# A change to a kernel

A Trainium2 kernel in raw Bass. Each change is traced through the code before it is run; then its result is given, and at the end why.

## The inputs

From the reference program:

~~~python
kernel_name = 'mk_gnn_resnorm_d1_gnn_r32_179265'
_drawn_inputs = setup_inputs
def setup_inputs(seed: int=0):
    np.random.seed(seed)
    _w = jnp.asarray
    def _rec_inputs():
        import jax
        import jax.numpy as jnp
        _gk = jax.random.key(seed)
        x = -0.0003713 + 1 * jax.random.normal(jax.random.fold_in(_gk, 1), (3125, 128), jnp.float32)
        src = jax.random.randint(jax.random.fold_in(_gk, 2), (50000,), 0, 3125, jnp.int32)
        dst = jax.random.randint(jax.random.fold_in(_gk, 3), (50000,), 0, 3125, jnp.int32)
        _o = jnp.argsort(dst, stable=True)
        src = src[_o]
        dst = dst[_o]
        return (x, src, dst)
    x, src, dst = _rec_inputs()
    def _L0_gnn_setup():
        import jax, jax.numpy as jnp
        import numpy as np
        N_NODES = 3125
        N_EDGES = 18750
        H = 128
        NUM_STEPS = 5
        key = jax.random.key(seed)
        ks = jax.random.split(key, 8)
        s = 0.05
        return {'x': jax.random.normal(ks[0], (N_NODES, H), dtype=jnp.float32), 'edge_index': jax.random.randint(ks[1], (2, N_EDGES), 0, N_NODES, dtype=jnp.int64), 'W_msg': jax.random.normal(ks[2], (H, H), dtype=jnp.float32) * s, 'b_msg': jax.random.normal(ks[3], (H,), dtype=jnp.float32) * s, 'W_ih': jax.random.normal(ks[4], (3 * H, H), dtype=jnp.float32) * s, 'W_hh': jax.random.normal(ks[5], (3 * H, H), dtype=jnp.float32) * s, 'b_ih': jax.random.normal(ks[6], (3 * H,), dtype=jnp.float32) * s, 'b_hh': jax.random.normal(ks[7], (3 * H,), dtype=jnp.float32) * s}
    _L0_gnn_all = _L0_gnn_setup()
    _L0_gnn_in = {k: v for k, v in _L0_gnn_all.items() if k in ('W_msg', 'b_msg', 'W_ih', 'W_hh', 'b_ih', 'b_hh')}
    del _L0_gnn_all
    return {'x': x, 'src': src, 'dst': dst, 'L0_gnn_W_msg': _L0_gnn_in['W_msg'], 'L0_gnn_b_msg': _L0_gnn_in['b_msg'], 'L0_gnn_W_ih': _L0_gnn_in['W_ih'], 'L0_gnn_W_hh': _L0_gnn_in['W_hh'], 'L0_gnn_b_ih': _L0_gnn_in['b_ih'], 'L0_gnn_b_hh': _L0_gnn_in['b_hh']}
def setup_inputs(seed=0):
    import zlib
    import numpy as np
    out = dict(_drawn_inputs(seed))
    spreads = {}
    factors = {}
    for name, (base, spread) in spreads.items():
        noise = np.random.default_rng([zlib.crc32(name.encode()), seed]).standard_normal(out[name].shape)
        drawn = base * np.exp(spread * noise) if base else spread * noise
        out[name] = jnp.asarray(drawn.astype(out[name].dtype))
    for name, factor in factors.items():
        out[name] = (out[name] * factor).astype(out[name].dtype)
    return out
~~~

## The kernel

This version passes the check below. Parts that the changes do not touch are left out, as marked.

~~~python
from contextlib import ExitStack
import concourse.bass as bass
from concourse import mybir
ALU = mybir.AluOpType
ACT = mybir.ActivationFunctionType
F32 = mybir.dt.float32
F32R = mybir.dt.float32r
BF16 = mybir.dt.bfloat16
I32 = mybir.dt.int32
U8 = mybir.dt.uint8
P = 128
H = 128
STEPS = 5
EPS = 1e-5
ROUND = 1.5 * 2.0 ** 23
GROUP = 16
RANGES = P // GROUP
PLANES = 3
WIN = 320
HALF = 64
REPEAT = 128
BANKS = 8
BANK = 512
COLS = 5
KEYS = 6
HIGH, LOW = 6, 22
DUP = 2
LEGS = 7
HOTS = 3
# ... lines 30 to 33 left out
LOG_256 = 5.545177444479562
R_BANK, Z_BANK, IN_BANK, HN_BANK = 0, 1, 2, 7
AGG_BANKS = (4, 5)
# ... lines 37 to 49 stand in the diff
GATES_AT_END = 4
BY_ACT = (2, 5, 8, 11)
def gnn_kernel(nc, x, src, dst, w_msg, b_msg, w_ih, w_hh, b_ih, b_hh, out):
    N = x.shape[0]
    E = src.shape[0]
    KT = -(-N // P)
    GT = P // GROUP
# ... lines 57 to 59 left out
    PT = GT // 2
    FULL_PAIRS = (KT - 1) * PT
    PAIRS = KT * PT
    NP = (KT - 1) * P + KLAST
    LW = NP // LEGS
    CW = -(-NP // (PLANES * RANGES * 4)) * 4
    WORDS = RANGES * CW
    WIDE = (LEGS - 1) * LW
    DR = 125
    DW = E // DR
    UNITS = -(-KT // 2)
    PIECES = UNITS
    FB = NP // BANKS
    SIDES = 2
# ... lines 74 to 77 left out
    with ExitStack() as ctx:
        def sb(name, shape, dt):
            return ctx.enter_context(nc.sbuf_tensor(name, shape, dt))
        def sem(name):
            return ctx.enter_context(nc.semaphore(name))
# ... lines 83 to 95 left out
            def next(self, name, shape, dt):
                size = 2 if dt == BF16 else 4
                for n in shape[1:]:
                    size *= n
                tensor = at(name, shape, dt, self.offset)
                self.offset += lines(size)
                return tensor
        kept = Row(0)
# ... lines 104 to 123 left out
        highT = counting.next("highT", [P, PAIRS * COLS, DUP], BF16)
        lowT = counting.next("lowT", [P, PAIRS * COLS, DUP], BF16)
        valT = counting.next("valT", [P, PAIRS * COLS, DUP], BF16)
# ... lines 127 to 138 left out
        first = apart.next("first", [P, NP], F32)
# ... lines 140 to 146 left out
        assert closing.offset <= AT_FIRST + NP * 4
        prep = Row(KT * WORDS * 4 - 40 * 1024)
# ... lines 149 to 155 stand in the diff
        plane = prep.next("plane", [P, SIDES, WIN], F32)
        word = prep.next("word", [P, SIDES, WIN], F32)
        whole_plane = prep.next("whole_plane", [P, SIDES, WIN], I32)
        line = prep.next("line", [P, SIDES, WIN], I32)
        rng = prep.next("rng", [P, SIDES, WIN], I32)
        low = prep.next("low", [P, SIDES, WIN], F32)
# ... lines 162 to 175 left out
        hT = sb("hT", [P, NP], F32)
        ident = sb("ident", [P, P], F32)
        wT = sb("wT", [P, 7, P], F32)
        bmsg = sb("bmsg", [P, H], F32)
        small = sb("small", [P, 40], F32)
        assert arena is not None
        PS = ctx.enter_context(nc.psum_tensor("PS", [P, BANKS, BANK], F32))
        bih = small[:, 0:3]
        bhh = small[:, 3:6]
        brz = small[:, 6:8]
        ones = small[:, 8:9]
        minus = small[:, 9:10]
        eps = small[:, 10:11]
# ... lines 189 to 202 stand in the diff
        pair_place = small[0:PAIRS, 32:33]
        flag = small[0:1, 33:34].bitcast(I32)
        def span(flat, b):
            return flat[:, b * LW:(b + 1) * LW]
        def segments(lo, hi):
            found = []
            while lo < hi:
                a, w = divmod(lo, WORDS)
                n = min(hi - lo, WORDS - w)
                found.append((a, w, w + n, lo))
                lo += n
            return found
        def width(u):
# ... lines 216 to 227 stand in the diff
        slots_made, slots_turned, slots_kept = sem("slots_made"), sem("slots_turned"), sem("slots_kept")
        distance_made, matched_made, repeats_made, matched_summed, flag_set = (
            sem(n) for n in ("distance_made", "matched_made", "repeats_made", "matched_summed", "flag_set"))
        w_turned, w_kept, x_turned, x_kept = (sem(n) for n in ("w_turned", "w_kept", "x_turned", "x_kept"))
        hots_ready, counted, count_kept = sem("hots_ready"), sem("counted"), sem("count_kept")
        stored = [sem("stored0"), sem("stored1")]
        stored_too = [sem("stored_too0"), sem("stored_too1")]
        spread_made, spread_used, late_made, late_used = (
            sem(n) for n in ("spread_made", "spread_used", "late_made", "late_used"))
        first_made, kept_by_act, kept_by_dve = (sem(n) for n in ("first_made", "kept_by_act", "kept_by_dve"))
        h_ready, msg_made, msg32_ready, high_ready, parts_ready = (
            sem(n) for n in ("h_ready", "msg_made", "msg32_ready", "high_ready", "parts_ready"))
        made_by_pool, made_by_act, ring_used = sem("made_by_pool"), sem("made_by_act"), sem("ring_used")
# ... lines 241 to 248 left out
        gs_index, gs_edges_in, gs_hot, gs_used, gs_summed, gs_agg_kept = (
            sem(n) for n in ("gs_index", "gs_edges_in", "gs_hot", "gs_used", "gs_summed", "gs_agg_kept"))
        gs_gates_made, gs_rz_ready, gs_half, gs_pre_ready, gs_cand_ready, gs_d_made, gs_zd_made = (
            sem(n) for n in ("gs_gates_made", "gs_rz_ready", "gs_half", "gs_pre_ready", "gs_cand_ready", "gs_d_made",
# ... lines 253 to 255 left out
        dst_2d = dst.rearrange("(a b) -> a b", b=DW)
        src_2d = src.rearrange("(a b) -> a b", b=DW)
        def by_tile(nodes, tiles, a, z):
            return nodes[a * P:z * P, :].rearrange("(k p) h -> p k h", p=P), tiles[:, a:z, :]
        def last_tile(nodes, tiles):
            return nodes[(KT - 1) * P:N, :], tiles[0:TAIL, KT - 1, :]
# ... lines 262 to 267 stand in the diff
            row = side * P // 2 + q * GROUP
            return (A[row:row + GROUP, k, :].rearrange("c (r w) -> c r w", r=RANGES),
# ... lines 270 to 274 left out
        SPREADS = tuple(segments(0, WIDE))
# ... lines 276 to 327 left out
        def msg_bank(t, i):
            return (MSG_BANKS_FIRST if t == 0 else MSG_BANKS)[(t * UNITS + i) % 2]
# ... lines 330 to 347 stand in the diff
                for p in range(PAIRS):
                    k, q = divmod(p, PT)
                    sp.wait_ge(count_kept, p + 1)
                    for side in range(1 if q in STORED_TOO else 2):
                        to, data = placing(p, side)
                        sp.dma_start(to, data).then_inc(stored[k % 2], 16)
            with sp.Else():
                sp.dma_start(g_dst[0:DR, :], dst_2d).then_inc(gs_src_in, 16)
                sp.dma_start(g_src[0:DR, :], src_2d).then_inc(gs_src_in, 16)
                with sp.Fori(0, STEPS) as t:
                    sp.wait_ge(gs_msg_kept, t * MU + (MU + 1))
                    nodes, tiles = by_tile(messages, g_msg, 0, KT - 1)
                    sp.dma_start(nodes, tiles).then_inc(gs_msg_stored, 16)
# ... lines 361 to 370 left out
        def _(pool):
# ... lines 372 to 378 left out
            nc.gpsimd.memset(ident[:, :], 0.0).then_inc(zeroed, 1)
            pool.wait_ge(zeroed, 1)
            nc.gpsimd.affine_select(out=ident[:, :], in_=ident[:, :], compare_op=ALU.not_equal, fill=1.0,
                                    base=0, pattern=[[-1, P]], channel_multiplier=1).then_inc(consts_made, 1)
            nc.gpsimd.memset(y[:, KT - 1, :], 0.0).then_inc(tail_zeroed, 1)
            nc.gpsimd.memset(minus, -1.0)
# ... lines 385 to 395 stand in the diff
            nc.gpsimd.iota(iota_low, pattern=[[1, LOW]], base=0, channel_multiplier=0,
# ... lines 397 to 405 stand in the diff
            pool.wait_ge(flag_set, 1)
            fast = pool.value_load(flag, min_val=0, max_val=1)
            with pool.If(fast == 1):
                for p in range(PAIRS):
                    if p % PT in STORED_TOO:
                        pool.wait_ge(count_kept, p + 1)
                        nc.gpsimd.dma_start(*placing(p, 1)).then_inc(stored_too[p // PT % 2], 16)
                pool.wait_ge(first_made, LEGS)
                for at_piece in SEQUENCE:
# ... lines 415 to 418 left out
                    for to, data in expansions(at_piece):
                        last = nc.gpsimd.tensor_copy(to, data)
                    last.then_inc(made_by_pool, 1)
            with pool.Else():
# ... lines 423 to 429 left out
                with pool.Fori(0, STEPS) as t:
                    pool.wait_ge(gs_msg_stored, t * 32 + (32 + 16))
                    hold_wait(t * (DW + 1) + 1)
                    with pool.Fori(0, DW) as e:
                        pool.wait_ge(gs_index, t * DW + (e + 1))
                        hold_wait(t * (DW + 1) + (e + 2))
                        nc.gpsimd.indirect_dma_start(
                            out=g_edge[0:DR, :], out_offset=None, in_=messages,
                            in_offset=bass.IndirectOffsetOnAxis(ap=g_index[0:DR, :], axis=0)).then_inc(gs_edges_in, 16)
                pool.wait_ge(gs_edges_in, 16 * DW * STEPS)
        @block.tensor
        def _(pe):
            def message(t, u):
# ... lines 443 to 445 left out
                else:
                    pe.wait_ge(x_kept, u // 2 + 1)
                if n_before >= 2:
                    pe.wait_ge(msg32_ready, n_before - 1)
                for k in range(2 * u, 2 * u + width(u)):
                    for side in range(2 if k == KT - 1 else 1):
                        n = rows(k)
                        mm = pe.matmul(PS[side * n:(side + 1) * n, msg_bank(t, u), k % 2 * H:(k % 2 + 1) * H],
                                       hT[:, k * P:k * P + n], wT[:, 6, :], start=True, stop=True)
# ... lines 455 to 465 stand in the diff
                for n, k in enumerate(QUADS[g]):
                    mm = pe.transpose(PS[0:rows(k), MSG_BANKS[g % 2], n * P:(n + 1) * P],
                                      hT[:, k * P:k * P + rows(k)], ident[:, :])
                mm.then_inc(out_turned, 1)
            pe.wait_ge(consts_made, 1)
            pe.wait_ge(below_made, 1)
# ... lines 472 to 486 stand in the diff
                if i == PLANE_AT:
# ... lines 488 to 495 stand in the diff
                    mm = pe.transpose(PS[:, bank, c * PAIRS:(c + 1) * PAIRS], edges, ident[0:PAIRS, 0:PAIRS])
                mm.then_inc(slots_turned, 1)
            pe.wait_ge(x_kept, 3)
            pe.wait_ge(matched_made, 1)
            pe.wait_ge(repeats_made, 1)
            pe.matmul(PS[0:1, SUM_BANK, 0:1], matched, ones[0:PAIRS, :], start=True, stop=False)
# ... lines 502 to 508 stand in the diff
                def count(p):
                    if p >= 2:
                        pe.wait_ge(count_kept, p - 1)
                    pe.wait_ge(hots_ready, p + 1)
                    for side in sides(p):
                        for n, c in enumerate(COLS_OF[side]):
                            mm = pe.matmul(PS[:, COUNT_BANKS[p % 2], side * CW:(side + 1) * CW],
                                           hot_key[:, p % HOTS, :, 3 * side + n], hot_row[:, p % HOTS, c, :],
                                           start=(n == 0), stop=(n == 2))
                    mm.then_inc(counted, 1)
                def both_parts(k, bank, moving):
                    last = 1 if k == KT - 1 else 2
                    for part in range(last):
                        mm = pe.matmul(PS[:, bank, 0:LW], parts[:, k, part, :], moving, start=(k == 0 and part == 0),
# ... lines 523 to 530 left out
                    return both_parts(k, j, spread[:, k % 2, j * LW:(j + 1) * LW])
                def last_leg(k):
                    pe.wait_ge(late_made, k + 1)
# ... lines 534 to 543 stand in the diff
                to_do = ITEMS[items_until(PAIRS):]
                whole = [(k, j) for k, j in to_do if k == KT - 2]
                for k, j in to_do:
# ... lines 547 to 556 left out
                def gates(t, b, units=()):
# ... lines 558 to 572 left out
                    for g, bank in enumerate((R_BANK, Z_BANK)):
                        mm = pe.matmul(PS[:, bank, 0:LW], wT[:, g, :], gb, start=False, stop=True)
# ... lines 575 to 583 left out
                def product(t, b, e):
                    at_piece = (t, b, e)
                    pe.wait_ge(*MADE[at_piece])
                    for k in range(2 * e, 2 * e + width(e)):
                        last = 1 if k == KT - 1 else 2
                        for part in range(last):
                            mm = pe.matmul(PS[:, AGG_BANKS[(t * LEGS + b) % 2], 0:LW], parts[:, k, part, :],
# ... lines 591 to 593 left out
                def step(t):
                    last = t == STEPS - 1
# ... lines 596 to 619 left out
                for t in range(1, STEPS):
                    step(t)
# ... lines 622 to 630 stand in the diff
                    pe.wait_ge(h_ready, t * BANKS + BANKS)
                    for u in range(MU):
                        pe.wait_ge(gs_msg_kept, t * MU + (u + 1))
                        for k in range(4 * u, min(4 * u + 4, KT)):
                            n = rows(k)
                            mm = pe.matmul(PS[0:n, 0, (k % 4) * H:(k % 4 + 1) * H], hT[:, k * P:k * P + n], wT[:, 6, :],
                                           start=True, stop=True)
                        mm.then_inc(gs_msg_made, 1)
# ... lines 639 to 641 left out
                    with pe.Fori(0, DW) as e:
                        pe.wait_ge(gs_edges_in, t * (16 * DW) + e * 16 + 16)
                        pe.wait_ge(gs_hot, t * DW + (e + 1))
                        for r in range(BANKS):
                            mm = pe.matmul(PS[:, r, 0:FB], g_edge[0:DR, :], g_hot[0:DR, r * FB:(r + 1) * FB],
                                           start=False, stop=False, skip_group_check=True)
                        mm.then_inc(gs_used, 1)
                    for r in range(BANKS):
                        mm = pe.matmul(PS[:, r, 0:FB], g_zero, g_iota[:, 0:FB], start=False, stop=True,
                                       skip_group_check=True)
                    mm.then_inc(gs_summed, 1)
                    pe.wait_ge(gs_agg_kept, t + 1)
                    for b in range(BANKS):
                        hb, gb = hT[:, b * FB:(b + 1) * FB], g_agg[:, b * FB:(b + 1) * FB]
                        pe.wait_ge(h_ready, t * BANKS + (BANKS + b))
                        for g in range(2):
                            pe.matmul(PS[:, 2 + g, 0:FB], wT[:, 3 + g, :], hb, start=True, stop=False)
                            pe.matmul(PS[:, 2 + g, 0:FB], wT[:, g, :], gb, start=False, stop=True)
                        pe.matmul(PS[:, 4, 0:FB], wT[:, 5, :], hb, start=True, stop=True)
                        pe.matmul(PS[:, 5, 0:FB], wT[:, 2, :], gb, start=True, stop=True).then_inc(gs_gates_made, 1)
                pe.wait_ge(h_ready, STEPS * BANKS + BANKS)
                for g in range(LEGS):
# ... lines 664 to 685 stand in the diff
                    nc.scalar.activation(parts[:, 2 * u:2 * u + 2, 0, :], msg32(t, u), ACT.Copy).then_inc(high_ready, 1)
                else:
                    nc.scalar.activation(parts[0:KLAST, KT - 1, 0, :], msg32(t, u)[0:KLAST, 0, :], ACT.Copy)
                    nc.scalar.activation(parts[KLAST:P, KT - 1, 1, :], msg32(t, u)[KLAST:P, 0, :],
                                         ACT.Copy).then_inc(high_ready, 1)
            def deviation(groups):
                for g in groups:
                    a, z = QUADS[g][0], QUADS[g][-1] + 1
                    act.wait_ge(quad_made, g + 1)
                    if z == KT:
# ... lines 696 to 702 stand in the diff
            act.wait_ge(planes_made, 1)
# ... lines 704 to 722 stand in the diff
            act.wait_ge(keys_zeroed, 1)
            act.wait_ge(slots_turned, KEY_AT + 1)
            nc.scalar.activation(keyT[:, :, 0:2], turned(KEY_BANKS[0])[:, :, 0:2], ACT.Copy)
            nc.scalar.activation(keyT[0:HALF, :, 2], turned(KEY_BANKS[0])[0:HALF, :, 2], ACT.Copy).then_inc(slots_kept, 1)
            act.wait_ge(flag_set, 1)
            fast = act.value_load(flag, min_val=0, max_val=1)
            with act.If(fast == 1):
                def keep_count(p):
# ... lines 731 to 736 left out
                    nc.scalar.activation(stage[:, p % STAGED, 0:n, :],
                                         PS[:, COUNT_BANKS[p % 2], 0:n * CW].rearrange("p (s w) -> p s w", s=n),
                                         ACT.Copy).then_inc(count_kept, 1)
                def spread_bytes(k, i):
                    a, w, z, lo = SPREADS[i]
# ... lines 742 to 744 left out
                        if k >= 2:
                            act.wait_ge(spread_used, (LEGS - 1) * (k - 1))
# ... lines 747 to 754 stand in the diff
                        spread_bytes(k, i)
                for k, i in CASTS[casts_until(PAIRS):]:
                    spread_bytes(k, i)
                for bank in (0, 2, 3, 5):
                    act.wait_ge(first_made, bank + 1)
                    nc.scalar.activation(first[:, bank * LW:(bank + 1) * LW], PS[:, bank, 0:LW], ACT.Copy).then_inc(kept_by_act, 1)
                def keep_agg(t, b):
# ... lines 762 to 765 left out
                    nc.scalar.activation(agg[b % 2], PS[:, AGG_BANKS[(t * LEGS + b) % 2], 0:LW], ACT.Copy).then_inc(agg_kept, 1)
# ... lines 767 to 781 left out
                def expand(t, b, e):
# ... lines 783 to 785 left out
                    for to, data in expansions(at_piece):
                        last = nc.scalar.activation(to, data, ACT.Copy)
# ... lines 788 to 835 left out
                keep_agg(t, b)
                sigmoids(t, b)
# ... lines 838 to 845 stand in the diff
                    last = nc.scalar.activation(g_agg.rearrange("p (r c) -> p r c", r=BANKS), PS[:, :, 0:FB], ACT.Copy)
                    last.then_inc(gs_agg_kept, 1)
                    for b in range(BANKS):
                        act.wait_ge(gs_gates_made, t * BANKS + (b + 1))
                        nc.scalar.activation(gate_r[:, 0:FB], PS[:, 2, 0:FB], ACT.Sigmoid, bias=brz[:, 0:1])
                        nc.scalar.activation(gate_z[0][:, 0:FB], PS[:, 3, 0:FB], ACT.Sigmoid, bias=brz[:, 1:2]).then_inc(gs_rz_ready, 1)
                        act.wait_ge(gs_pre_ready, t * BANKS + (b + 1))
                        nc.scalar.activation(cand[:, 0:FB], pre_n[:, 0:FB], ACT.Tanh, bias=bih[:, 2:3]).then_inc(gs_cand_ready, 1)
# ... lines 854 to 859 left out
        def _(dve):
            order = [0]
            def link(ins):
                order[0] += 1
                ins.then_inc(prep_chain, 1)
                dve.wait_ge(prep_chain, order[0])
# ... lines 866 to 890 left out
            def statistics(g):
# ... lines 892 to 901 left out
                for k in QUADS[g]:
                    last = nc.vector.bn_stats(stats[0:rows(k), k, :], y[0:rows(k), k, :])
                last.then_inc(stats_made, 1)
                dve.wait_ge(stats_made, g + 1)
                for k in QUADS[g]:
                    last = nc.vector.bn_aggr(mv[0:rows(k), k, :], stats[0:rows(k), k, :])
                last.then_inc(quad_made, 1)
            def norm(groups):
                for g in groups:
# ... lines 911 to 916 left out
                    dve.wait_ge(rstd_made, g + 1)
                    for k in QUADS[g]:
# ... lines 919 to 945 stand in the diff
            dve.wait_ge(src_in, 32)
            nc.vector.tensor_scalar(planes, nodes, -(WORDS - 1) / 2, 1.0 / WORDS, ALU.add, ALU.mult).then_inc(planes_made, 1)
            dve.wait_ge(planes_made, 1)
            link(nc.vector.scalar_tensor_tensor(out=words, in0=planes, scalar=-float(WORDS), in1=nodes, op0=ALU.mult, op1=ALU.add))
            link(nc.vector.tensor_scalar(all_lines, words, -(LOW - 1) / 2, 1.0 / LOW, ALU.add, ALU.mult))
            nc.vector.scalar_tensor_tensor(out=low[0:PAIRS, :, :], in0=all_lines, scalar=-float(LOW), in1=words,
                                           op0=ALU.mult, op1=ALU.add).then_inc(slots_made, 1)
            link(nc.vector.tensor_scalar(ranges, all_lines, -(HIGH - 1) / 2, 1.0 / HIGH, ALU.add, ALU.mult))
            nc.vector.scalar_tensor_tensor(out=high[0:PAIRS, :, :], in0=ranges, scalar=-float(HIGH), in1=all_lines,
                                           op0=ALU.mult, op1=ALU.add).then_inc(slots_made, 1)
            dve.wait_ge(win_dst_in, 32)
# ... lines 957 to 961 left out
            for s in range(SIDES):
                last = nc.vector.scalar_tensor_tensor(out=word[0:PAIRS, s, 0:WIN - REPEAT], in0=win_dst[0:PAIRS, s, REPEAT:WIN],
# ... lines 964 to 968 left out
            def high_and_low(k):
# ... lines 970 to 973 left out
                nc.vector.tensor_tensor(hot_low[:, k % 2, :, :].rearrange("p n (b d) -> p n b d", d=DUP),
                                        iota_low.rearrange("p (b d) -> p b d", d=DUP).unsqueeze(1).to_broadcast([P, PT * COLS, LOW // DUP, DUP]),
                                        lowT[:, pairs_of(k), :].unsqueeze(2).to_broadcast([P, PT * COLS, LOW // DUP, DUP]),
                                        ALU.is_equal).then_inc(factors_made, 1)
            def high_times_value(k):
                dve.wait_ge(factors_made, 3 * k + 1)
# ... lines 980 to 985 stand in the diff
            nc.vector.tensor_copy(keyT[:, :, 4:6], turned[:, :, 3:5])
            nc.vector.tensor_copy(keyT[HALF:P, :, 3], turned[HALF:P, :, 2]).then_inc(keys_kept, 1)
            dve.wait_ge(lines_made, 1)
            dve.wait_ge(slots_kept, HIGH_AT + 1)
# ... lines 990 to 994 left out
            dve.wait_ge(slots_kept, KEY_AT + 1)
# ... lines 996 to 998 left out
            with dve.If(fast == 1):
                def one_hots(p):
                    k, q = divmod(p, PT)
                    n = COLS if p < FULL_PAIRS else len(COLS_OF[0])
                    if p >= HOTS:
                        dve.wait_ge(counted, p - HOTS + 1)
# ... lines 1005 to 1008 left out
                    highs = hot_high[:, k % 2, q * COLS:q * COLS + n, :, :]
                    lows = hot_low[:, k % 2, q * COLS:q * COLS + n, :].rearrange("p c (b d) -> p c b d", d=DUP)
                    nc.vector.tensor_tensor(
# ... lines 1012 to 1017 stand in the diff
                        high_times_value(k + 1)
                for p in range(PAIRS):
                    one_hots(p)
                    if 1 <= p < 1 + UNITS - SOONER:
                        message(0, SOONER + p - 1)
# ... lines 1023 to 1025 left out
                for k in range(KT):
# ... lines 1027 to 1030 left out
                    a, w, z, lo = segments(WIDE, NP)[0]
# ... lines 1032 to 1161 left out
~~~

## The check

Each version is built for the chip and then run in the instruction-level simulator with its race detector on. The run must end, and the outputs must be finite and agree with the reference within bounds. A version can fail by a data race, a semaphore race, a deadlock, NaN or inf, wrong values, a read of memory that it has not written, or a refusal by the build. The simulator fills memory that was never written with NaN and refuses most reads of bytes that still belong to an earlier tile.

## Change 1, to the kernel above

~~~diff
--- before.py
+++ after.py
@@ -37,13 +37,17 @@
 MSG_BANKS = (3, 6)
 COUNT_BANKS = (6, 7)
 LATE_BANK = 6
-W_BANKS = (6, 5)
-X_BANKS = (3, 2)
-SLOT_BANKS = (0, 1, 7)
-KEY_BANKS = (6, 0)
+W_MSG_BANK, W_BANK = 5, 3
+X_BANKS = (3, 2, 3, 3, 3, 3, 3)
+SLOT_BANKS = (0, 1, 2)
+KEY_BANKS = (6, 7)
 MSG_BANKS_FIRST = (4, 5)
 ROWS_BANK, SUM_BANK = 0, 3
-SOONER = 4
+ROW_BANKS = (1, 7)
+SOONER = 6
+X_SOONER = 3
+TILES_SOONER = 4
+REST_AT, W_AT = 1, 4
 SPREAD_AT, USE_AT = 7, 9
 STORED_TOO = (0, 3)
 GATES_AT = 6
@@ -149,7 +153,9 @@
         w_raw = prep.next("w_raw", [P, 7, P], F32)
         thr_row = prep.next("thr_row", [P, SIDES, PAIRS], F32)
         below = prep.next("below", [P, SIDES, PAIRS], F32)
-        row_of = prep.next("row_of", [P, SIDES, DW], I32)
+        at_row = prep.next("at_row", [P, SIDES, PAIRS], F32R)
+        edges_dst = prep.next("edges_dst", [P, DW], I32)
+        edges_dst_r = prep.next("edges_dst_r", [P, DW], F32R)
         before_too = prep.next("before_too", [P, DW], F32)
         win_src = prep.next("win_src", [P, SIDES, WIN], I32)
         win_dst = prep.next("win_dst", [P, SIDES, WIN], I32)
@@ -189,14 +195,12 @@
         key_mid = small[:, 11:12]
         key_far = small[:, 12:13]
         thr = small[0:PAIRS, 13:15]
-        row_f = small[0:PAIRS, 15:17]
         before = small[0:PAIRS, 17:19]
         start_f = small[0:PAIRS, 19:21]
         matched = small[0:PAIRS, 21:22]
         repeats = small[0:PAIRS, 22:24]
-        first_dst_f = small[0:DR, 24:25]
-        first_dst = small[0:DR, 25:26].bitcast(I32)
-        row_i = small[0:PAIRS, 26:28].bitcast(I32)
+        ends_f = small[0:DR, 24:26]
+        ends = small[:, 26:28].bitcast(I32)
         start_i = small[0:PAIRS, 28:30].bitcast(I32)
         pair_no = small[0:PAIRS, 30:31].bitcast(I32)
         pair_tile = small[0:PAIRS, 31:32].bitcast(I32)
@@ -216,12 +220,14 @@
             return min(2, KT - 2 * u)
         def tiles_of(u):
             return slice(2 * u, 2 * u + width(u))
-        dst_in, w_in, b_in, x_in = sem("dst_in"), sem("w_in"), sem("b_in"), [sem("x_in0"), sem("x_in1")]
+        b_in, x_in = sem("b_in"), [sem("x_in0"), sem("x_in1")]
+        ends_in, edges_in, w_msg_in, w_in = sem("ends_in"), sem("edges_in"), sem("w_msg_in"), sem("w_in")
         tail_zeroed, zeroed, consts_made, keys_zeroed, lines_made = (
             sem(n) for n in ("tail_zeroed", "zeroed", "consts_made", "keys_zeroed", "lines_made"))
         prep_chain = sem("prep_chain")
-        below_made, rows_counted, rows_set, rows_in, starts_set = (
-            sem(n) for n in ("below_made", "rows_counted", "rows_set", "rows_in", "starts_set"))
+        below_made, at_row_made, rows_counted, edges_kept, rows_picked, starts_set = (
+            sem(n) for n in ("below_made", "at_row_made", "rows_counted", "edges_kept", "rows_picked", "starts_set"))
+        slots_kept_too, w_msg_turned, w_msg_kept = sem("slots_kept_too"), sem("w_msg_turned"), sem("w_msg_kept")
         src_in, win_dst_in = sem("src_in"), sem("win_dst_in")
         planes_made, planes_kept, keys_kept, factors_made = (
             sem(n) for n in ("planes_made", "planes_kept", "keys_kept", "factors_made"))
@@ -262,6 +268,7 @@
         COLS_OF = ((0, 1, 2), (2, 3, 4))
         def sides(p):
             return range(2 if p < FULL_PAIRS else 1)
+        W_PARTS = (range(0, 4), range(4, 6))
         PLANE_AT, LOW_AT, HIGH_AT, KEY_AT = range(4)
         def placing(p, side):
             k, q = divmod(p, PT)
@@ -330,18 +337,21 @@
         block = ctx.enter_context(nc.Block())
         @block.sync
         def _(sp):
-            with nc.allow_non_contiguous_dma(reason="the first edge of each row, 125 numbers"):
-                sp.dma_start(first_dst, dst_2d[:, 0:1]).then_inc(dst_in, 16)
+            with nc.allow_non_contiguous_dma(reason="the last edge of each row, 125 numbers"):
+                sp.dma_start(ends[0:DR, 0:1], dst_2d[:, DW - 1:DW]).then_inc(ends_in, 16)
+            sp.dma_start(edges_dst[0:DR, :], dst_2d).then_inc(edges_in, 16)
             for a, z in ((0, 6), (6, 12)):
                 nodes, tiles = by_tile(x, y, a, z)
                 sp.dma_start(tiles, nodes).then_inc(x_in[0], 16)
-            sp.wait_ge(rows_in, 32)
+            sp.wait_ge(win_dst_in, 32)
             for a, z in ((12, 18), (18, KT - 1)):
                 nodes, tiles = by_tile(x, y, a, z)
                 sp.dma_start(tiles, nodes).then_inc(x_in[1], 16)
             sp.wait_ge(tail_zeroed, 1)
             nodes, tile = last_tile(x, y)
             sp.dma_start(tile, nodes).then_inc(x_in[1], 16)
+            sp.dma_start(w_raw[:, 0:3, :], w_ih.rearrange("(g p) h -> p g h", p=P)).then_inc(w_in, 16)
+            sp.dma_start(w_raw[:, 3:6, :], w_hh.rearrange("(g p) h -> p g h", p=P)).then_inc(w_in, 16)
             sp.wait_ge(flag_set, 1)
             fast = sp.value_load(flag, min_val=0, max_val=1)
             with sp.If(fast == 1):
@@ -385,11 +395,6 @@
             nc.gpsimd.memset(eps, EPS)
             nc.gpsimd.memset(key_mid, -(P + 1) / 2)
             nc.gpsimd.memset(key_far, P / 2).then_inc(consts_made, 1)
-            pool.wait_ge(rows_set, 1)
-            for s in range(SIDES):
-                nc.gpsimd.indirect_dma_start(
-                    out=row_of[0:PAIRS, s, :], out_offset=None, in_=dst_2d,
-                    in_offset=bass.IndirectOffsetOnAxis(ap=row_i[:, s:s + 1], axis=0)).then_inc(rows_in, 16)
             nc.gpsimd.memset(keyT[:, :, :], 0.0).then_inc(keys_zeroed, 1)
             nc.gpsimd.iota(iota_high.rearrange("p a d -> p (a d)"), pattern=[[1, HIGH], [0, DUP]], base=0,
                            channel_multiplier=0, allow_small_or_imprecise_dtypes=True)
@@ -397,9 +402,9 @@
                            allow_small_or_imprecise_dtypes=True)
             nc.gpsimd.iota(iota_key.rearrange("p m c -> p (m c)"), pattern=[[1, P], [0, KEYS]], base=1,
                            channel_multiplier=0, allow_small_or_imprecise_dtypes=True).then_inc(lines_made, 1)
-            pool.wait_ge(starts_set, 1)
             for data, to, landed_in in ((src_2d, win_src, src_in), (dst_2d, win_dst, win_dst_in)):
                 for s in range(SIDES):
+                    pool.wait_ge(starts_set, s + 1)
                     nc.gpsimd.indirect_dma_start(
                         out=to[0:PAIRS, s, :], out_offset=None, in_=data,
                         in_offset=bass.IndirectOffsetOnAxis(ap=start_i[:, s:s + 1], axis=1)).then_inc(landed_in, 16)
@@ -455,11 +460,19 @@
                 mm.then_inc(msg_made, 1)
             def turn_nodes(i):
                 if i >= 2:
-                    pe.wait_ge(x_kept, i - 1)
+                    pe.wait_ge(x_kept, i - 1 if i < X_SOONER else i)
                 for k in range(4 * i, min(4 * i + 4, KT)):
                     n = rows(k)
-                    mm = pe.transpose(PS[:, X_BANKS[i % 2], (k % 4) * P:(k % 4) * P + n], y[0:n, k, :], ident[0:n, 0:n])
+                    mm = pe.transpose(PS[:, X_BANKS[i], (k % 4) * P:(k % 4) * P + n], y[0:n, k, :], ident[0:n, 0:n])
                 mm.then_inc(x_turned, 1)
+            def turn_weights(i):
+                pe.wait_ge(w_in, 32)
+                pe.wait_ge(x_kept, -(-KT // 4))
+                if i:
+                    pe.wait_ge(w_kept, i)
+                for n, g in enumerate(W_PARTS[i]):
+                    mm = pe.transpose(PS[:, W_BANK, n * P:(n + 1) * P], w_raw[:, g, :], ident[:, :])
+                mm.then_inc(w_turned, 1)
             def turn_back(g):
                 if g >= 2:
                     pe.wait_ge(y_made, g - 1)
@@ -472,15 +485,18 @@
             for s in range(SIDES):
                 mm = pe.matmul(PS[0:PAIRS, ROWS_BANK, s:s + 1], below[0:DR, s, 0:PAIRS], ones[0:DR, :], start=True, stop=True)
             mm.then_inc(rows_counted, 1)
+            pe.wait_ge(edges_kept, 1)
+            pe.wait_ge(at_row_made, 1)
+            for s in range(SIDES):
+                pe.matmul(PS[0:PAIRS, ROW_BANKS[s], 0:DW], at_row[0:DR, s, 0:PAIRS], edges_dst_r[0:DR, :],
+                          start=True, stop=True).then_inc(rows_picked, 1)
             pe.wait_ge(consts_made, 3)
-            pe.wait_ge(w_in, 48)
-            for g in range(7):
-                mm = pe.transpose(PS[:, W_BANKS[g // 4], (g % 4) * P:(g % 4 + 1) * P], w_raw[:, g, :], ident[:, :])
-            mm.then_inc(w_turned, 1)
+            pe.wait_ge(w_msg_in, 16)
+            pe.transpose(PS[:, W_MSG_BANK, 0:P], w_raw[:, 6, :], ident[:, :]).then_inc(w_msg_turned, 1)
             pe.wait_ge(x_in[0], 32)
-            for i in range(3):
+            for i in range(X_SOONER):
                 turn_nodes(i)
-            pe.wait_ge(w_kept, 1)
+            pe.wait_ge(w_msg_kept, 1)
             for u in range(SOONER):
                 message(0, u)
             for i, slots in enumerate((plane, low, high, key)):
@@ -488,8 +504,6 @@
                     pe.wait_ge(planes_kept, 1)
                 else:
                     pe.wait_ge(slots_made, i)
-                if i == KEY_AT:
-                    pe.wait_ge(slots_kept, PLANE_AT + 1)
                 for bank, c in (tuple((SLOT_BANKS[i], c) for c in range(COLS)) if i < KEY_AT else
                                 tuple((KEY_BANKS[side], c) for side in range(SIDES) for c in COLS_OF[side])):
                     edges = slots[0:PAIRS, :, :].rearrange("p s w -> p (s w)")[:, c * P:(c + 1) * P]
@@ -502,7 +516,6 @@
             for s in range(SIDES):
                 mm = pe.matmul(PS[0:1, SUM_BANK, 0:1], repeats[:, s:s + 1], minus[0:PAIRS, :], start=False, stop=(s == 1))
             mm.then_inc(matched_summed, 1)
-            pe.wait_ge(x_in[1], 48)
             pe.wait_ge(flag_set, 1)
             fast = pe.value_load(flag, min_val=0, max_val=1)
             with pe.If(fast == 1):
@@ -534,10 +547,17 @@
                     return both_parts(k, LATE_BANK, late[:, k % LATE, :])
                 for p in range(PAIRS):
                     count(p)
-                    if 3 + p < -(-KT // 4):
-                        turn_nodes(3 + p)
+                    if p == 0:
+                        pe.wait_ge(x_in[1], 48)
+                    if X_SOONER + p < -(-KT // 4):
+                        turn_nodes(X_SOONER + p)
+                    if W_AT <= p < W_AT + len(W_PARTS):
+                        turn_weights(p - W_AT)
                     if SOONER + p < UNITS:
                         message(0, SOONER + p)
+                    if p == USE_AT:
+                        pe.wait_ge(slots_kept_too, 3)
+                        pe.wait_ge(w_kept, len(W_PARTS))
                     for k, j in ITEMS[items_until(p):items_until(p + 1)]:
                         wide(k, j).then_inc(spread_used, 1)
                 pe.wait_ge(count_kept, PAIRS)
@@ -622,9 +642,12 @@
                 pe.wait_ge(h_ready, STEPS * LEGS)
                 turn_back(LEGS - 1)
             with pe.Else():
-                for i in range(3, -(-KT // 4)):
+                pe.wait_ge(x_in[1], 48)
+                for i in range(X_SOONER, -(-KT // 4)):
                     turn_nodes(i)
-                pe.wait_ge(x_kept, -(-KT // 4))
+                for i in range(len(W_PARTS)):
+                    turn_weights(i)
+                pe.wait_ge(w_kept, len(W_PARTS))
                 pe.wait_ge(gs_consts, 1)
                 pe.wait_ge(h_ready, BANKS)
                 with pe.Fori(0, STEPS) as t:
@@ -664,22 +687,27 @@
                     turn_back(g)
         @block.scalar
         def _(act):
-            act.dma_start(w_raw[:, 6, :], w_msg).then_inc(w_in, 16)
-            act.dma_start(w_raw[:, 0:3, :], w_ih.rearrange("(g p) h -> p g h", p=P)).then_inc(w_in, 16)
-            act.dma_start(w_raw[:, 3:6, :], w_hh.rearrange("(g p) h -> p g h", p=P)).then_inc(w_in, 16)
+            with nc.allow_non_contiguous_dma(reason="the last edge of each row but one, 124 numbers"):
+                act.dma_start(ends[1:DR, 1:2], dst_2d[0:DR - 1, DW - 1:DW]).then_inc(ends_in, 16)
+            act.dma_start(w_raw[:, 6, :], w_msg).then_inc(w_msg_in, 16)
             act.dma_start(bmsg[:, :], bass.AP(tensor=b_msg.tensor, offset=b_msg.offset,
                                               ap=[[0, P], [1, H]])).then_inc(b_in, 16)
             with nc.allow_non_contiguous_dma(reason="biases to partitions, 384 numbers each"):
                 act.dma_start(bih, b_ih.rearrange("(g p) -> p g", p=P)).then_inc(b_in, 16)
                 act.dma_start(bhh, b_hh.rearrange("(g p) -> p g", p=P)).then_inc(b_in, 16)
-            act.wait_ge(w_turned, 1)
-            nc.scalar.activation(wT[:, 0:4, :], PS[:, W_BANKS[0], :].rearrange("p (g h) -> p g h", g=4), ACT.Copy)
-            nc.scalar.activation(wT[:, 4:7, :], PS[:, W_BANKS[1], 0:3 * P].rearrange("p (g h) -> p g h", g=3),
-                                 ACT.Copy).then_inc(w_kept, 1)
+            act.wait_ge(edges_in, 16)
+            nc.scalar.activation(edges_dst_r[0:DR, :], edges_dst[0:DR, :], ACT.Copy).then_inc(edges_kept, 1)
+            act.wait_ge(w_msg_turned, 1)
+            nc.scalar.activation(wT[:, 6, :], PS[:, W_MSG_BANK, 0:P], ACT.Copy).then_inc(w_msg_kept, 1)
+            def keep_weights(i):
+                g, n = W_PARTS[i][0], len(W_PARTS[i])
+                act.wait_ge(w_turned, i + 1)
+                nc.scalar.activation(wT[:, g:g + n, :], PS[:, W_BANK, 0:n * P].rearrange("p (g h) -> p g h", g=n),
+                                     ACT.Copy).then_inc(w_kept, 1)
             def keep_nodes(i):
                 lo, hi = 4 * i * P, min(4 * (i + 1) * P, NP)
                 act.wait_ge(x_turned, i + 1)
-                nc.scalar.activation(hT[:, lo:hi], PS[:, X_BANKS[i % 2], 0:hi - lo], ACT.Copy).then_inc(x_kept, 1)
+                nc.scalar.activation(hT[:, lo:hi], PS[:, X_BANKS[i], 0:hi - lo], ACT.Copy).then_inc(x_kept, 1)
             def high_part(t, u):
                 act.wait_ge(msg32_ready, t * UNITS + u + 1)
                 if width(u) == 2:
@@ -696,7 +724,7 @@
                         nc.scalar.activation(std[0:KLAST, z - 1, 0:1], mv[0:KLAST, z - 1, 1:2], ACT.Sqrt, bias=eps[0:KLAST, :])
                         z -= 1
                     nc.scalar.activation(std[:, a:z, 0], mv[:, a:z, 1], ACT.Sqrt, bias=eps).then_inc(std_made, 1)
-            for i in range(3):
+            for i in range(X_SOONER):
                 keep_nodes(i)
             for u in range(SOONER):
                 high_part(0, u)
@@ -704,19 +732,19 @@
             nc.scalar.activation(plane[0:PAIRS, :, :], whole_plane[0:PAIRS, :, :], ACT.Copy).then_inc(planes_kept, 1)
             def turned(bank):
                 return PS[:, bank, 0:COLS * PAIRS].rearrange("p (c n) -> p n c", c=COLS)
-            def twice(i):
-                return turned(SLOT_BANKS[i]).unsqueeze(3).to_broadcast([P, PAIRS, COLS, DUP])
-            def by_pair(kept):
-                return kept[:, :, :].rearrange("p (n c) d -> p n c d", c=COLS)
-            act.wait_ge(slots_turned, PLANE_AT + 1)
-            nc.scalar.activation(by_pair(valT), twice(PLANE_AT), ACT.Exp, scale=LOG_256).then_inc(slots_kept, 1)
-            act.wait_ge(slots_turned, LOW_AT + 1)
-            nc.scalar.activation(by_pair(lowT), twice(LOW_AT), ACT.Copy).then_inc(slots_kept, 1)
-            act.wait_ge(slots_turned, HIGH_AT + 1)
-            nc.scalar.activation(by_pair(highT), twice(HIGH_AT), ACT.Copy).then_inc(slots_kept, 1)
+            def keep_slots(i, pairs, kept):
+                to = (valT, lowT, highT)[i][:, :, :].rearrange("p (n c) d -> p n c d", c=COLS)[:, pairs, :, :]
+                data = turned(SLOT_BANKS[i])[:, pairs, :].unsqueeze(3).to_broadcast([P, len(range(PAIRS)[pairs]), COLS, DUP])
+                nc.scalar.activation(to, data, *((ACT.Exp, 0.0, LOG_256) if i == PLANE_AT else (ACT.Copy,))).then_inc(kept, 1)
+            pairs_sooner, pairs_rest = slice(0, TILES_SOONER * PT), slice(TILES_SOONER * PT, PAIRS)
+            for i in (PLANE_AT, LOW_AT):
+                act.wait_ge(slots_turned, i + 1)
+                keep_slots(i, pairs_sooner, slots_kept)
             act.wait_ge(consts_made, 3)
             act.wait_ge(slots_made, KEY_AT)
             nc.scalar.activation(apart_key[0:PAIRS, :, :], key[0:PAIRS, :, :], ACT.Abs, bias=key_mid[0:PAIRS, :]).then_inc(distance_made, 1)
+            act.wait_ge(slots_turned, HIGH_AT + 1)
+            keep_slots(HIGH_AT, pairs_sooner, slots_kept)
             act.wait_ge(distance_made, 1)
             nc.scalar.activation(apart_key[0:PAIRS, :, :], apart_key[0:PAIRS, :, :], ACT.Sign, scale=-1.0, bias=key_far[0:PAIRS, :],
                                  accum_out=matched).then_inc(matched_made, 1)
@@ -747,8 +775,12 @@
                     nc.scalar.activation(spread[:, k % 2, lo:lo + z - w], A_bytes[:, k, w:z, a], ACT.Copy).then_inc(spread_made, 1)
                 for p in range(PAIRS):
                     keep_count(p)
-                    if 3 + p < -(-KT // 4):
-                        keep_nodes(3 + p)
+                    if X_SOONER + p < -(-KT // 4):
+                        keep_nodes(X_SOONER + p)
+                    if REST_AT <= p < REST_AT + len(SLOT_BANKS):
+                        keep_slots(p - REST_AT, pairs_rest, slots_kept_too)
+                    if W_AT <= p < W_AT + len(W_PARTS):
+                        keep_weights(p - W_AT)
                     if 1 <= p < 1 + UNITS - SOONER:
                         high_part(0, SOONER + p - 1)
                     for k, i in CASTS[casts_until(p):casts_until(p + 1)]:
@@ -838,8 +870,10 @@
                 candidate(t, b)
                 deviation(range(LEGS - 3, LEGS))
             with act.Else():
-                for i in range(3, -(-KT // 4)):
+                for i in range(X_SOONER, -(-KT // 4)):
                     keep_nodes(i)
+                for i in range(len(W_PARTS)):
+                    keep_weights(i)
                 act.sem_inc(h_ready, BANKS)
                 with act.Fori(0, STEPS) as t:
                     act.wait_ge(gs_summed, t + 1)
@@ -919,27 +953,26 @@
                         n = rows(k)
                         nc.vector.tensor_scalar(y[0:n, k, :], y[0:n, k, :], mv[0:n, k, 0:1], rstd[0:n, k, 0:1],
                                                 ALU.subtract, ALU.mult).then_inc(res_made, 1)
+            nc.vector.memset(ends[0:1, 1:2], -1)
             dve.wait_ge(consts_made, 1)
             link(nc.vector.tensor_scalar(pair_tile, pair_no, 2, None, ALU.logical_shift_right))
             link(nc.vector.scalar_tensor_tensor(out=thr[:, 0:1], in0=pair_tile, scalar=float(P // 2), in1=pair_place,
                                                 op0=ALU.mult, op1=ALU.add))
             link(nc.vector.tensor_scalar(thr[:, 1:2], thr[:, 0:1], float(P // 2), None, ALU.add))
-            dve.wait_ge(dst_in, 16)
-            link(nc.vector.tensor_copy(first_dst_f, first_dst))
-            nc.vector.tensor_scalar(below[0:DR, :, :], thr_row[0:DR, :, :], first_dst_f, None, ALU.is_gt).then_inc(below_made, 1)
+            dve.wait_ge(ends_in, 32)
+            link(nc.vector.tensor_copy(ends_f, ends[0:DR, :]))
+            nc.vector.tensor_scalar(below[0:DR, :, :], thr_row[0:DR, :, :], ends_f[:, 0:1], None, ALU.is_gt).then_inc(below_made, 1)
+            dve.wait_ge(below_made, 1)
+            nc.vector.scalar_tensor_tensor(out=at_row[0:DR, :, :], in0=thr_row[0:DR, :, :], scalar=ends_f[:, 1:2],
+                                           in1=below[0:DR, :, :], op0=ALU.is_gt, op1=ALU.subtract).then_inc(at_row_made, 1)
             dve.wait_ge(rows_counted, 1)
-            link(nc.vector.tensor_scalar(row_f, PS[0:PAIRS, ROWS_BANK, 0:SIDES], -1.0, 0.0, ALU.add, ALU.max))
-            nc.vector.tensor_copy(row_i, row_f).then_inc(rows_set, 1)
-            dve.wait_ge(b_in, 48)
-            nc.vector.tensor_tensor(brz, bih[:, 0:2], bhh[:, 0:2], ALU.add)
-            dve.wait_ge(rows_in, 32)
             for s in range(SIDES):
-                last = nc.vector.tensor_scalar(before_too[0:PAIRS, :], row_of[0:PAIRS, s, :], thr[:, s:s + 1], 0.0,
-                                               ALU.is_lt, ALU.add, accum_out=before[:, s:s + 1])
-                link(last)
-            link(nc.vector.scalar_tensor_tensor(out=start_f, in0=row_f, scalar=float(DW), in1=before,
-                                                op0=ALU.mult, op1=ALU.add))
-            nc.vector.tensor_scalar(start_i, start_f, float(E - WIN), None, ALU.min).then_inc(starts_set, 1)
+                dve.wait_ge(rows_picked, s + 1)
+                link(nc.vector.tensor_scalar(before_too[0:PAIRS, :], PS[0:PAIRS, ROW_BANKS[s], 0:DW], thr[:, s:s + 1], 0.0,
+                                             ALU.is_lt, ALU.add, accum_out=before[:, s:s + 1]))
+                link(nc.vector.scalar_tensor_tensor(out=start_f[:, s:s + 1], in0=PS[0:PAIRS, ROWS_BANK, s:s + 1], scalar=float(DW),
+                                                    in1=before[:, s:s + 1], op0=ALU.mult, op1=ALU.add))
+                nc.vector.tensor_scalar(start_i[:, s:s + 1], start_f[:, s:s + 1], float(E - WIN), None, ALU.min).then_inc(starts_set, 1)
             both(0, range(SOONER))
             nodes, groups_dst = win_src[0:PAIRS, :, :], win_dst[0:PAIRS, :, :]
             planes, words, all_lines, ranges, keys = (t[0:PAIRS, :, :] for t in (whole_plane, word, line, rng, key))
@@ -980,6 +1013,8 @@
                 nc.vector.tensor_tensor(hot_high[:, k % 2, :, :, :], hot_high[:, k % 2, :, :, :],
                                         valT[:, pairs_of(k), :].unsqueeze(2).to_broadcast([P, PT * COLS, HIGH, DUP]),
                                         ALU.mult).then_inc(factors_made, 1)
+            dve.wait_ge(b_in, 48)
+            nc.vector.tensor_tensor(brz, bih[:, 0:2], bhh[:, 0:2], ALU.add)
             dve.wait_ge(keys_zeroed, 1)
             dve.wait_ge(slots_turned, KEY_AT + 1)
             turned = PS[:, KEY_BANKS[1], 0:COLS * PAIRS].rearrange("p (c n) -> p n c", c=COLS)
@@ -1012,6 +1047,8 @@
                         hot_row[:, p % HOTS, 0:n, :].rearrange("p c (a b d) -> p c a b d", a=HIGH, d=DUP),
                         highs.unsqueeze(3).to_broadcast([P, n, HIGH, LOW // DUP, DUP]),
                         lows.unsqueeze(2).to_broadcast([P, n, HIGH, LOW // DUP, DUP]), ALU.mult).then_inc(hots_ready, 1)
+                    if (k + 1, q) == (TILES_SOONER, HOTS - 1):
+                        dve.wait_ge(slots_kept_too, 3)
                     if k + 1 < KT and q == HOTS - 1:
                         high_and_low(k + 1)
                     if k + 1 < KT and q == PT - 1:
~~~

### Trace

1. Hunks in order.
 - Constants: banks for weights, nodes, slots and keys are reassigned. `SOONER` goes 4→6. `X_SOONER=3`, `TILES_SOONER=4`, `REST_AT=1`, `W_AT=4` are new.
 - Arena: `row_of` (3200 B) gives way to `at_row` (800), `edges_dst` (1600) and `edges_dst_r` (1600).
 - `small`: `ends_f` takes columns 24:26, `ends` takes 26:28.
 - Semaphores: `dst_in`, `rows_set`, `rows_in` go. `ends_in`, `edges_in`, `w_msg_in`, `at_row_made`, `edges_kept`, `rows_picked`, `slots_kept_too`, `w_msg_turned`, `w_msg_kept` come.
 - Sync: loads last edges and all edges, later `w_ih` and `w_hh`.
 - Pool: the row gather goes, and `starts_set` is waited per side.
 - PE: row pick by matmul, `w_msg` first, other weights at p=4,5.
 - ACT: matching copies, slots in two portions.
 - DVE: new start search; the `b_in` wait and `brz` move down; a `slots_kept_too` wait is added.

2. Sizes: KT=25, PT=4, PAIRS=100, UNITS=13, DR=125, DW=400. NP=3136 divides by both 7 and 8, so KLAST=64. Prep grows by 800 B plus rounding. Its total cannot be formed, because the later allocations are left out.

3. Is the new start equal to the old one? `below` marks rows whose last edge is under the threshold; its column sum is the row index r. `at_row` is (thr > previous last) minus `below`, a one at row r only. For row 0 the previous last is -1, so thr=0 gives 1. The matmul copies row r, DVE counts entries below thr, and start = 400r + count. Past the last edge r=125 and the picked row is zero, giving 50400, clipped to 49680. The values are right. Both operands are written as F32R by ACT and DVE; values up to 3124 need 12 significant bits. The Trainium skill does not say how many F32R keeps.

4. Who writes `ends` before it is read? Sync writes [0:125, 0], ACT writes [1:125, 1], and DVE's memset writes [0, 1]: disjoint bytes. `dve.wait_ge(ends_in, 32)` needs both DMAs in full. The memset precedes three linked DVE instructions whose completions are waited for. `ends_f` is linked before use, and `dve.wait_ge(below_made, 1)` orders `below` before the subtraction.

5. Does the start search deadlock? PE waits `below_made`, then `edges_kept` (ACT after `edges_in`) and `at_row_made` (DVE). DVE then waits `rows_counted` and `rows_picked` 1, 2. Pool waits `starts_set` 1, 2. Sync's `win_dst_in` 32 comes after its own edge load was issued. No cycle. DVE reads bank 1 while PE may write bank 7: different banks. Bank 0 is not written again until `planes_kept`. Each DVE instruction has one PSUM tensor input.

6. Early banks. `w_msg` goes to bank 5, and message 1 uses bank 5 after `pe.wait_ge(w_msg_kept, 1)`. Nodes 0, 1, 2 use banks 3, 2, 3, and node 2 waits `x_kept` 1. Slots use 0, 1, 2; bank 2 was released by `x_kept` 2, waited for inside messages 2 and later. Keys use 6 and 7; bank 7's pick was read before `starts_set`, hence before the windows existed. The dropped `slots_kept` wait guarded key bank 0, now unused for keys. Sum bank 3 follows `pe.wait_ge(x_kept, 3)`.

7. Counting loop. p=0: `x_in[1]` 48, node group 3 waits `x_kept` 3, message 6 waits `x_kept` 4, which ACT gives at its p=0. p=3: group 6 waits 6. p=4: weights wait `x_kept` 7; p=5 waits `w_kept` 1. Message 12 falls at p=6 and DVE reads it at p=7. Count 9 waits `hots_ready` 10, which is later in DVE order, so banks 4 and 5 are free by p=9. ACT's remaining slots fall at p=1,2,3 on banks 0,1,2. `pe.wait_ge(slots_kept_too, 3)` and `w_kept` 2 stand at p=9 before the items; `items_until` itself is left out.

8. Do the late slots reach DVE? Tiles 0 to 3 are 16 pairs, kept early. `high_and_low(4)` is reached at k=3, q=2, p=14, exactly where `dve.wait_ge(slots_kept_too, 3)` sits. ACT signals it by p=3, so neither stale data nor a cycle results.

9. Does late `w_raw` collide with `A`? If `A` begins at zero, w_raw at 64640 lies in tiles 15 and 16, stored from p=60 on. The store waits `count_kept` 61, behind PE's count 60, behind the weight transposes at p=5. Ordered.

10. What went with the moved `dve.wait_ge(b_in, 48)`? Before, it stood ahead of `both(0, range(SOONER))`. Now it stands after the window arithmetic and the function definitions. `bmsg` is loaded by ACT's queue with `.then_inc(b_in, 16)`. PE's `message` has `start=True, stop=True` and adds no bias. `bmsg` is [P,H], the layout of the message result in PSUM, and the DVE stage that yields `msg32_ready` follows. So the six early messages on DVE appear to read `bmsg` with no wait ahead.

11. Could another wait cover it? `ends_in` and `w_msg_in` belong to earlier DMAs on ACT's queue. The Trainium skill's DMA page states that completion is not FIFO per issuing engine and that only the full semaphore count shows landed data. No other printed wait before `both` counts `b_in`. The body of DVE's `message` is left out, so a wait of its own there cannot be ruled out; in the version before, none was needed.

12. The new banks, semaphores and start search close. The unresolved place is `bmsg`: the one printed wait that ordered its load ahead of the DVE messages now stands behind them. The forecast is a data race between that DMA and the first DVE message, held with moderate confidence because the reading line is not printed.

Verdict before the run: it fails with a data race (chance of passing: 45 in 100).

### Result

The version failed with a data race.

~~~text
RaceCondition: Single-core race (core 0)
READ(bmsg) without proper synchronization with prior op WRITE(bmsg) that updates b_in to 16, but this READ only waited on b_in >= 0. The prior op is SDMA packets on HWDGE queue of Activation (qActDynamicHW) engines 0,1,2,3,4,5,6,7,8,9,10,11,12,13,14,15 (#2 on engine 0).
Prior Instruction I-5289 : ACT DMACopy out=[dt.float32@bmsg_set:[[128, 128], [1, 128]]] in=[dt.float32@in_L0_gnn_b_msg_set:[[0, 128], [1, 128]]] queue=qActDynamicHW mode=Copy oob_is_err=True cce_op=AluOpType.bypass single_packet=False ant_dge_precooked=True  update:S[b_in]+=16
Current Instruction I-6642 : DVE TensorTensor wait:S[msg_made]>=1 out=[dt.float32@msg32_first_76_set:[[512, 128], [1, 256]]] in=[dt.float32@PS_set+2048:[[4096, 128], [1, 256]], dt.float32@bmsg_set:[[128, 128], [0, 2], [1, 128]]] op=AluOpType.add  update:S[msg32_ready]++1
~~~

## Trying a fix

Step 10 found this fault: I-6642 is the DVE message addition, reading `bmsg` with `b_in` only known as 0, while I-5289 is ACT's load. A full count of 48 is needed before `both(0, range(SOONER))`; a wait there also covers the later `brz` addition.

~~~diff
--- before.py
+++ after.py
@@ -974,4 +974,5 @@
                                                     in1=before[:, s:s + 1], op0=ALU.mult, op1=ALU.add))
                 nc.vector.tensor_scalar(start_i[:, s:s + 1], start_f[:, s:s + 1], float(E - WIN), None, ALU.min).then_inc(starts_set, 1)
+            dve.wait_ge(b_in, 48)
             both(0, range(SOONER))
             nodes, groups_dst = win_src[0:PAIRS, :, :], win_dst[0:PAIRS, :, :]
@@ -1014,5 +1015,4 @@
                                         valT[:, pairs_of(k), :].unsqueeze(2).to_broadcast([P, PT * COLS, HIGH, DUP]),
                                         ALU.mult).then_inc(factors_made, 1)
-            dve.wait_ge(b_in, 48)
             nc.vector.tensor_tensor(brz, bih[:, 0:2], bhh[:, 0:2], ALU.add)
             dve.wait_ge(keys_zeroed, 1)
~~~

All three loads counted by `b_in` are then complete before the first `bmsg` read, and `brz` follows on the same engine. The loads wait for nothing that DVE gives, so no cycle arises, and both `starts_set` increments still come first. The main risk is a second race in the reassigned banks or the late slot and weight copies, which the first one hid; steps 6 to 9 argue against it, but left-out lines remain. Chance of passing: 80 in 100.

The patched version passed the check.

The run confirms that the wait before `both(0, range(SOONER))` closes the race and that no second fault shows in the check; the patched version was not run on a chip. It is a cure, though the first message also waits for `bih` and `bhh`, which only the later `brz` add needs of these two places, so that overlap is given up. A separate semaphore on the `bmsg` load would keep it.

## Why change 1 failed

The deciding rule is on the DMA page of the Trainium skill: of the counts of a DMA's semaphore only the full one shows that its data has landed, and the message shows a read with no count of `b_in` waited for. Before the change, `dve.wait_ge(b_in, 48)` stood in the start search, ahead of `both`, and covered, among others, the `brz` add and the message add. A chip has the same unordered read and could add stale bytes; whether the DMA loses the race in practice is not run.

The trace in hindsight. Steps 10 and 11 decided it: the moved wait, and the search for any other wait that might cover `bmsg`. Both rested partly on the left-out DVE message body, and the message settles that doubt.

The sizes of steps 1 and 2 hold: 2·100·4 = 800 and 800+1600+1600−3200 = 800. Step 9 rested on a guess about where `A` begins, and step 3 left open how many bits F32R keeps. The failing result settles neither; the patched version has the same lines, and the check found no fault in them.

To carry over. When a semaphore wait is moved later on an engine, list everything that increments that semaphore and find each access that relied on the wait, on that engine or on another engine ordered behind it; a wait placed for one consumer may also be the only cover for another. The wait may move as far as the first such access on its own engine or, for each such access on another engine, the last signal behind which that access is ordered, whichever comes first, unless something else orders that access.
